# A change to a kernel

A Trainium2 kernel in raw Bass. Each change is traced through the code before it is run; then its result is given, and at the end why.

## The inputs

From the reference program:

~~~python
kernel_name = 'mk_seq_postln_d1_jaxref_r4_b46bf4'
~~~

The reference program's inputs, by name, type and shape:

~~~text
L0_attn_x: float32 [2, 2048, 256]
L0_attn_w_qkv: float32 [768, 256]
L0_attn_w_o: float32 [256, 256]
L0_attn_ln1_g: float32 [256]
L0_attn_ln1_b: float32 [256]
L0_attn_ln2_g: float32 [256]
L0_attn_ln2_b: float32 [256]
L0_attn_mlp_w1: float32 [1024, 256]
L0_attn_mlp_b1: float32 [1024]
L0_attn_mlp_w2: float32 [256, 1024]
L0_attn_mlp_b2: float32 [256]
L0_ffn_wqkv: float32 [2, 256, 1536]
L0_ffn_q_scale: float32 [2, 64]
L0_ffn_k_scale: float32 [2, 64]
L0_ffn_wo: float32 [2, 512, 256]
L0_ffn_ln_g: float32 [2, 256]
L0_ffn_ln_b: float32 [2, 256]
L0_ffn_w1: float32 [2, 256, 1364]
L0_ffn_b1: float32 [2, 1364]
L0_ffn_w2: float32 [2, 682, 256]
L0_ffn_b2: float32 [2, 256]
~~~

## The kernel

This version passes the check below. Parts that the changes do not touch are left out, as marked.

~~~python
from contextlib import ExitStack
import concourse.bass as bass
import numpy as np
from concourse import mybir
F32 = mybir.dt.float32
F32R = mybir.dt.float32r
ALU = mybir.AluOpType
ACT = mybir.ActivationFunctionType
AX = mybir.AxisListType
P = 128
B, SEQ, D = 2, 2048, 256
TOK = B * SEQ
NCH = TOK // P
U = 4
ITERS = NCH // U
KD = D // P
GT = 4 * P
NGRP = TOK // GT
LAYERS = 2
EPS = 1e-5
RING = 4
SPLIT = 8
MASKED = -1.0e30
BIG = 3.0e38
# ... lines 25 to 38 left out
    def head(self, p, i):
        row, tiles = p % self.HPT, 2 * (p // self.HPT)
        return (tiles + i) * self.HPT + row
ATT_A = Attention(heads=16, dim=16, rows=48, row_step=64, ahead=1)
ATT_B = Attention(heads=8, dim=64, rows=64, row_step=64, ahead=2)
class Mlp:
    def __init__(self, hidden, tile, gated):
        self.H, self.FT, self.gated = hidden, tile, gated
        self.NF = -(-hidden // tile)
        self.rows = [min(tile, hidden - tile * f) for f in range(self.NF)]
        self.IN = hidden * (2 if gated else 1)
        self.WCOLS = KD * self.IN + self.NF * D
MLP_A = Mlp(4 * D, P, False)
MLP_B = Mlp(int(D * 4 * 2 / 3), 114, True)
WA = max(ATT_A.WCOLS, ATT_B.WCOLS)
WM = max(MLP_A.WCOLS, MLP_B.WCOLS)
def build(nc, io):
    x_state = nc.dram_tensor("x_state", ((LAYERS + 1) * TOK, D), F32, kind="Internal").ap()
    x_state_sh = nc.dram_tensor("x_state_sh", ((LAYERS + 1) * (TOK + P), P), F32, kind="Internal").ap()
    x_mid = nc.dram_tensor("x_mid", (TOK, D), F32, kind="Internal").ap()
    x_mid_sh = nc.dram_tensor("x_mid_sh", (TOK + P, P), F32, kind="Internal").ap()
    ctx = ExitStack()
    with ctx:
        def sbuf(name, shape, dt=F32, at=ctx):
            return at.enter_context(nc.sbuf_tensor(name, shape, dt))
        def sem(name):
            return ctx.enter_context(nc.semaphore(name))
        bank = [ctx.enter_context(nc.psum_tensor(f"bank{i}", [P, 512], F32)) for i in range(8)]
# ... lines 67 to 137 left out
        hid = [sbuf(f"hid{i}", [P, GT], at=m_ctx) for i in range(RING)]
# ... lines 139 to 150 left out
        def sems(prefix, names):
            return {n: sem(f"{prefix}_{n}") for n in names.split()}
# ... lines 153 to 158 left out
        SA = sems("a", " ".join(n for n in att_names.split() if n not in
                                "k_proj q_squared k_squared norm2_part norm2_ready rnorm_ready rope_ready q_parts k_parts q_rot k_rot".split()))
        SB = sems("b", " ".join(n for n in att_names.split() if n not in
# ... lines 162 to 165 left out
        MA = sems("ma", " ".join(n for n in mlp_names.split() if n not in ("hid_ready", "u_lo_pool", "out_store")))
        MB = sems("mb", mlp_names)
        def next_mlp(c):
            return MLP_A if c is ATT_A else MLP_B
        def wait_apart(eng, *waits):
            values = [(s, v if isinstance(v, int) else eng.snap(v)) for s, v in waits]
            for _, v in values:
                if not isinstance(v, int):
                    eng.lower_val(v)
            eng.wait_ge(consts_set, 1)
            for s, v in values:
                eng.wait_ge(s, v)
# ... lines 178 to 191 left out
        def load_attention_weights(sp, which, splits):
            if splits is not None:
                sp.wait_ge(wm_split, splits * SPLIT)
            sp.dma_start(w_raw[:, 0:which.shape[-1]], which).then_inc(wa_loaded, 16)
        def load_mlp_weights(sp, which, splits):
            sp.wait_ge(wa_split, splits * SPLIT)
            sp.dma_start(w_raw[:, 0:which.shape[-1]], which).then_inc(wm_loaded, 16)
        def sp_attention(sp, c, S, layer):
            gated = c is ATT_B
            def load(n_local, slot):
                rows = bass.ds(n_local * P, P) if not isinstance(n_local, int) else slice(n_local * P, n_local * P + P)
                if c is ATT_A:
                    sp.dma_start(x_in[:, slot, 0:2, :].rearrange("p a d -> p (a d)"),
                                 io["x"][rows, :]).then_inc(S[f"load{slot}"], 16)
                    return
                srow = bass.ds(layer * TOK + n_local * P, P)
                hrow = bass.ds(layer * (TOK + P) + n_local * P, P)
                s = S[f"load{slot}"]
                sp.dma_start(x_in[:, slot, 0:3:2, :], x_state[srow, :].rearrange("p (a d) -> p a d", a=2)).then_inc(s, 16)
                sp.dma_start(x_in[:, slot, 1, :], x_state_sh[hrow, :]).then_inc(s, 16)
                sp.dma_start(rope_in[:, slot, :], io["rope"][rows, :]).then_inc(s, 16)
# ... lines 213 to 258 left out
        def sp_mlp(sp, c, S, layer, opening=False):
            def token_rows(ap, start, cols=slice(0, D)):
                r = bass.ds(start, GT) if not isinstance(start, int) else slice(start, start + GT)
                return ap[r, cols].rearrange("(c p) d -> p c d", p=P)
            def load_old(t_local, slot):
                sp.dma_start(g_old[slot][:], token_rows(io["x"] if c is MLP_A else x_state, t_local * GT)).then_inc(
                    S[f"old{slot}"], 16)
            def load(t_local, slot):
                s = S[f"load{slot}"]
                halves = [g_in[slot][:, :, i, :] for i in range(3)]
                if c is MLP_A:
                    sp.dma_start(g_in[slot][:, :, 0:2, :].rearrange("p c a d -> p c (a d)"),
                                 token_rows(x_mid, t_local * GT)).then_inc(s, 16)
                    return
                sp.dma_start(halves[0], token_rows(x_mid, t_local * GT, slice(0, P))).then_inc(s, 16)
                sp.dma_start(halves[1], token_rows(x_mid_sh, t_local * GT, slice(0, P))).then_inc(s, 16)
                sp.dma_start(halves[2], token_rows(x_mid, t_local * GT, slice(P, D))).then_inc(s, 16)
# ... lines 276 to 341 left out
        def product3(out, a_hi, a_lo, b_hi, b_lo, first, last):
            nc.tensor.matmul(out, a_hi, b_hi, start=first, stop=False)
            nc.tensor.matmul(out, a_hi, b_lo, start=False, stop=False)
            return nc.tensor.matmul(out, a_lo, b_hi, start=False, stop=last)
        def pe_attention(pe, c, S, layer):
# ... lines 347 to 369 left out
            def transpose_x(m, slot):
                if c is ATT_A:
                    pe.wait_ge(S["z_ready"], m + 1)
                    src = z[:, :]
                else:
                    pe.wait_ge(S[f"load{slot}"], load_count(c, m, slot))
                    src = x_in[:, slot, 0:2, :].rearrange("p a d -> p (a d)")
                for k in range(KD):
                    mm = nc.tensor.transpose(work[1][:, k * P:k * P + P], src[:, k * P:k * P + P], ident[:])
                mm.then_inc(S["xt_ready"], 1)
            def transpose_tiles(bank_, source, tile0, done):
                for i in range(4):
                    mm = nc.tensor.transpose(bank_[:, i * P:i * P + P], source[:, (tile0 + i) * P:(tile0 + i + 1) * P],
                                             ident[:])
                mm.then_inc(done, 1)
            def transpose_stack(n, part):
                if part == 0:
                    pe.wait_ge(S["qk_lo"], 2 * n + 2)
                elif part == 1:
                    pe.wait_ge(S["v_copied"], n + 1)
                else:
                    pe.wait_ge(S["kt_copied"], n * 2 + (part - 1))
                src = (k_stack if part < 2 else q_stack)[:].rearrange("p h s d -> p (h s d)").bitcast(F32)
                transpose_tiles(work[1 + part % 2], src, 4 * (part % 2), S["kt_ready" if part < 2 else "qt_ready"])
            def transpose_qk(n, projected):
                for i, (rotated, squared, done) in enumerate((("q_rot", "q_squared", "qt_ready"),
                                                              ("k_rot", "k_squared", "kt_ready"))):
                    if projected is not None:
                        pe.wait_ge(S[squared], projected + 1)
                    pe.wait_ge(S[rotated], n + 1)
                    transpose_tiles(work[1 + i], rot[i], 0, S[done])
# ... lines 401 to 414 left out
            def transpose_probs(g, p):
                pe.wait_ge(S["probs_ready"], g * c.NP + (p + 1))
                for i in range(4):
                    mm = nc.tensor.transpose(probs_t[p % 2][:, i * P:i * P + P], probs[p % 2][:, i * P:i * P + P],
                                             ident[:])
                mm.then_inc(S["pt_ready"], 1)
            def value_pair(g, e, p):
                by, k, per = evacuator(c, p)
                pe.wait_ge(S[by], g * per + (k + 1))
                for hh in range(2):
                    h = c.head(p, hh)
                    cols = slice(h * c.DH, h * c.DH + c.DH)
                    for blk, slot in ((0, (e - 1) % U), (1, e)):
                        i = 2 * hh + blk
                        mm = nc.tensor.matmul(heads_out[:, cols], pt[p % 2][:, i * P:i * P + P], v_tok[slot][:, cols],
                                              start=(blk == 0), stop=(blk == 1))
                mm.then_inc(S["pv_done"], 1)
            def output(g, more):
                pe.wait_ge(S["o_ready"], g + 1)
                if more[2] and c is ATT_B:
                    pe.wait_ge(S["v_copied"], g + 3)
                for k in range(c.KO):
                    mm = nc.tensor.transpose(work[0][:, k * P:k * P + P], o_tok[:, k * P:k * P + P], ident[:])
                mm.then_inc(S["ot_ready"], 1)
            def out_project(g):
                pe.wait_ge(S["o_hi"], g + 1)
                pe.wait_ge(S["o_lo"], g + 1)
                for k in range(c.KO):
                    mm = product3(work[0][:, 0:D], o_hi[:, k * P:k * P + P], o_lo[:, k * P:k * P + P],
                                  wo_hi[:, k, :], wo_lo[:, k, :], k == 0, k == c.KO - 1)
                mm.then_inc(S["wo_ready"], 1)
# ... lines 446 to 463 left out
            def step_a(g, e, j, g_local, more):
                for p in range(c.NP):
# ... lines 466 to 470 left out
                    if more[1]:
                        if p < 2:
                            project(g + 1, p)
                        elif p < 6:
                            transpose_stack(g + 1, p - 2)
                    if p == 0:
# ... lines 477 to 479 left out
                    else:
                        if p == 1 and more[-1]:
                            pe.wait_ge(S["o_ready"], g)
                        value_pair(g, e, p - 1)
                    if p == 2 and more[-1]:
                        output(g - 1, more)
                    if p == 4 and more[-1]:
                        out_project(g - 1)
                    if p == 6 and more[2]:
                        transpose_x(g + 2, (e + 2) % U)
                if not more[1]:
# ... lines 491 to 494 left out
            def step(g, e, j, g_local, more):
                n = g + c.AHEAD
                for p in range(c.NP):
                    transpose_probs(g, p)
                    if p + 2 < c.NP:
                        score_pair(g, e, p + 2)
                    if more[2] and p < 3:
                        project(n, p)
                    if p == 0:
# ... lines 504 to 510 left out
                    score_pair(g + 1, (e + 1) % U, 0)
                output(g, more)
                if more[1]:
                    score_pair(g + 1, (e + 1) % U, 1)
                if more[c.AHEAD + 1]:
                    transpose_x(n + 1, (e + c.AHEAD + 1) % U)
                if not more[1]:
                    pe_mlp(pe, next_mlp(c), MB, layer, opening=True)
                out_project(g)
            attention_loop(pe, c, layer, prologue, step_a if c is ATT_A else step)
            pe.wait_ge(S["y_ready"], NCH if layer is None else layer * NCH + NCH)
        def load_count(c, n, slot):
            per = 16 if c is ATT_A else 48
            return (n - slot) * (per // U) + per
        def evacuator(c, p):
            if c is ATT_A:
                return ("pt_dve", p // 2, 4) if p % 2 == 0 else ("pt_act", p // 2, 4)
            return ("pt_dve", 0, 1) if p == 0 else ("pt_act", p - 1, 3)
        def pe_mlp(pe, c, S, layer, opening=False):
            w1_hi = wm_hi[:, 0:KD * c.IN].rearrange("p (k n) -> p k n", k=KD)
            w1_lo = wm_lo[:, 0:KD * c.IN].rearrange("p (k n) -> p k n", k=KD)
            w2_hi = wm_hi[:, KD * c.IN:c.WCOLS].rearrange("p (k n) -> p k n", k=c.NF)
            w2_lo = wm_lo[:, KD * c.IN:c.WCOLS].rearrange("p (k n) -> p k n", k=c.NF)
            h_banks, xt_banks = bank[0:4], bank[4:6]
            y_banks = [bank[6:8], bank[2:4]]
            def transpose_z(t):
                pe.wait_ge(S["z_ready"], t + 1)
                for k in range(KD):
                    for i in range(4):
                        mm = nc.tensor.transpose(xt_banks[k][:, i * P:i * P + P], g_z[:, i, k * P:k * P + P], ident[:])
                mm.then_inc(S["xt_ready"], 1)
            def hidden(t, f, steady):
                r = c.rows[f]
                if c.gated:
                    if f >= 2:
                        pe.wait_ge(S["hid_ready"], t * c.NF + (f - 1))
                    elif f == 1 and steady:
                        pe.wait_ge(S["y_added"], t * 4)
                    targets = [(h_banks[(2 * f) % 4], c.H + f * c.FT), (h_banks[(2 * f + 1) % 4], f * c.FT)]
                else:
                    if f >= 4:
                        pe.wait_ge(S["gate_ready"], t * c.NF + (f - 3))
                    elif f == 2 and steady:
                        pe.wait_ge(S["y_added"], t * 4)
                    targets = [(h_banks[f % 4], f * c.FT)]
                for out, c0 in targets:
                    for k in range(KD):
                        mm = product3(out[0:r, :], w1_hi[:, k, c0:c0 + r], w1_lo[:, k, c0:c0 + r],
                                      g_h_hi[:, k, :], g_h_lo[:, k, :], k == 0, k == KD - 1)
                    mm.then_inc(S["in_ready"], 1)
            def down(t, half):
                for f in range(c.NF):
                    r = c.rows[f]
                    if half == 0:
                        pe.wait_ge(S["u_hi"], t * c.NF + (f + 1))
                        if c.gated:
                            pe.wait_ge(S[["u_lo_dve", "u_lo_pool"][f % 2]], t * 3 + (f // 2 + 1))
                        else:
                            pe.wait_ge(S["u_lo_dve"], t * c.NF + (f + 1))
                    for i in range(2):
                        ch = 2 * half + i
                        mm = product3(y_banks[half][i][:, 0:D], u_hi[0:r, f, ch * P:ch * P + P], u_lo[0:r, f, ch * P:ch * P + P],
                                      w2_hi[0:r, f, :], w2_lo[0:r, f, :], f == 0, f == c.NF - 1)
                mm.then_inc(S["y_ready"], 1)
            def group(t, more, steady=True):
                pe.wait_ge(S["h_hi"], t + 1)
                pe.wait_ge(S["h_lo"], t + 1)
                for f in range(c.NF):
                    hidden(t, f, steady)
                if more:
                    transpose_z(t + 1)
                down(t, 0)
                down(t, 1)
# ... lines 584 to 593 left out
        def _(pe):
            pe.wait_ge(consts_loaded, 16)
            pe_attention(pe, ATT_A, SA, None)
            pe_mlp(pe, MLP_A, MA, None)
            with pe.Fori(0, LAYERS) as layer:
                pe_attention(pe, ATT_B, SB, layer)
                pe_mlp(pe, MLP_B, MB, layer)
        def piece(cols, i):
            w = -(-cols // SPLIT)
            return slice(i * w, min(cols, i * w + w))
        def pieces_of_step(c, j, e):
            if not isinstance(j, int) or j < ITERS - 1:
                return []
            n = 4 if c is ATT_A else 3
            return list(range(n * e, min(SPLIT, n * e + n)))
        def split_low(eng, engine, lo, hi, hi_done, done, cols, i, before):
            eng.wait_ge(hi_done, before * SPLIT + (i + 1))
            at = piece(cols, i)
            engine.tensor_tensor(lo[:, at], w_raw[:, at], hi[:, at].bitcast(F32), ALU.subtract).then_inc(done, 1)
        def dve_attention(v, c, S, layer):
# ... lines 614 to 616 left out
            def heads(ap, n=None):
                return ap.rearrange("p (h d) -> p h d", d=c.DH)
            def layer_norm_stats(m, slot):
                v.wait_ge(S[f"load{slot}"], load_count(c, m, slot))
                nc.vector.bn_stats(stats[:], x_in[:, slot, 0:2, :].rearrange("p a d -> p (a d)")).then_inc(S["ln_stats"], 1)
                wait_apart(v, (S["ln_stats"], m + 1))
                nc.vector.bn_aggr(mean_var[:], stats[:]).then_inc(S["ln_aggr"], 1)
                v.wait_ge(S["ln_aggr"], m + 1)
                nc.vector.tensor_scalar_add(var_eps[:], mean_var[:, 1:2], EPS).then_inc(S["ln_var"], 1)
            def normalize(m, slot):
                v.wait_ge(S["ln_rstd"], m + 1)
                nc.vector.tensor_scalar(z[:], x_in[:, slot, 0:2, :].rearrange("p a d -> p (a d)"), mean_var[:, 0:1], rstd[:], ALU.subtract,
                                        ALU.mult).then_inc(S["z_ready"], 1)
            def h_transposed(m):
                v.wait_ge(S["xt_ready"], m + 1)
                if c is ATT_A:
                    for k in range(KD):
                        ins = nc.vector.tensor_scalar(h32[:, k * P:k * P + P], work[1][:, k * P:k * P + P],
                                                      vec_a[:, k:k + 1], vec_a[:, 2 + k:3 + k], ALU.mult, ALU.add)
                    ins.then_inc(S["h32_ready"], 1)
                else:
                    v.wait_ge(S["h_hi"], m + 1)
                    nc.vector.tensor_tensor(h_lo[:], work[1][:, 0:D], h_hi[:].bitcast(F32),
                                            ALU.subtract).then_inc(S["h_lo"], 1)
            def split_qk_low(n):
                v.wait_ge(S["qk_hi"], 2 * n + 2)
                q_src = work[1][:, 0:256].rearrange("p (h d) -> p h d", d=c.DH)
                k_src = work[1][:, 256:512].rearrange("p (h d) -> p h d", d=c.DH)
                nc.vector.scalar_tensor_tensor(q_stack[:, :, 2, :], q_src, c.DH ** -0.5, q_stack[:, :, 0, :].bitcast(F32),
                                               ALU.mult, ALU.subtract).then_inc(S["qk_lo"], 1)
                nc.vector.tensor_tensor(k_stack[:, :, 1, :], k_src, k_stack[:, :, 0, :].bitcast(F32),
                                        ALU.subtract).then_inc(S["qk_lo"], 1)
            def norms(n, i):
                v.wait_ge(S[["q_squared", "k_squared"][i]], n + 1)
                nc.vector.tensor_reduce(norm2[:, 8 * i:8 * i + 8], heads(squares[i][:]), AX.X,
                                        ALU.add).then_inc(S["norm2_part"], 1)
                if i == 1:
                    v.wait_ge(S["norm2_part"], 2 * n + 2)
                    nc.vector.tensor_scalar_max(norm2c[:], norm2[:], 1e-24).then_inc(S["norm2_ready"], 1)
            def rotate_q(n):
                v.wait_ge(S["rope_ready"], n + 1)
                v.wait_ge(S["q_squared"], n + 1)
                rotate(nc.vector, 0, S["q_parts"])
                v.wait_ge(S["q_parts"], 4 * n + 3)
                nc.vector.tensor_tensor(cos_part[0][:], cos_part[0][:], squares[0][:], ALU.add).then_inc(S["q_parts"], 1)
            def scale_rotated(n):
                for i, summed, done in ((0, "q_parts", "q_rot"), (1, "k_parts", "k_rot")):
                    v.wait_ge(S[summed], 4 * n + 4)
                    v.wait_ge(S["rnorm_ready"], n + 1)
                    r = rnorm[:, 8 * i:8 * i + 8].unsqueeze(2).to_broadcast([P, c.NH, c.DH])
                    nc.vector.tensor_tensor(heads(rot[i][:]), heads(cos_part[i][:]), r, ALU.mult).then_inc(S[done], 1)
            def copy_q_t(n, half=0):
                v.wait_ge(S["qt_ready"], n * c.TB + (half + 1))
                q_t = q_t_a if c is ATT_A else q_t_b
                nc.vector.tensor_copy(q_t[:, 4 * half:4 * half + 4, :].rearrange("p t q -> p (t q)"),
                                      work[1 + half][:]).then_inc(S["qt_copied"], 1)
            def mask_pair(g, e, p, it=None, first=False):
                waits = [(S["scores_ready"], g * c.NP + (p + 1))]
# ... lines 675 to 686 left out
            def copy_probs(g, p):
                by, k, per = evacuator(c, p)
                if by != "pt_dve":
                    return
                v.wait_ge(S["pt_ready"], g * c.NP + (p + 1))
                if p >= 2:
                    v.wait_ge(S["pv_done"], g * c.NP + (p - 1))
                nc.vector.tensor_copy(pt[p % 2][:], probs_t[p % 2][:]).then_inc(S["pt_dve"], 1)
            def normalize_heads(g, e):
                v.wait_ge(S["pv_done"], g * c.NP + c.NP)
                nc.vector.reciprocal(inv_sum[:, 0:c.NH], row_sum[:, e % 2, 0:c.NH]).then_inc(S["inv_ready"], 1)
                v.wait_ge(S["inv_ready"], g + 1)
                r = inv_sum[:, 0:c.NH].unsqueeze(2).to_broadcast([P, c.NH, c.DH])
                nc.vector.tensor_tensor(heads(o_tok[:, 0:c.OC]), heads(heads_out[:, 0:c.OC]), r,
                                        ALU.mult).then_inc(S["o_ready"], 1)
            def split_o(g):
                v.wait_ge(S["ot_ready"], g + 1)
                v.wait_ge(S["o_hi"], g + 1)
                nc.vector.tensor_tensor(o_lo[:, 0:c.OC], work[0][:, 0:c.OC], o_hi[:, 0:c.OC].bitcast(F32),
                                        ALU.subtract).then_inc(S["o_lo"], 1)
            def add_residual(g, e):
                v.wait_ge(S["wo_ready"], g + 1)
                per = 16 if c is ATT_A else 32
                v.wait_ge(S[f"store{e % 2}"], (g - e % 2) * (per // 2) + per)
                res = x_in[:, e, 0:2, :] if c is ATT_A else x_in[:, e, 0:3:2, :]
                nc.vector.tensor_tensor(y_out[:, e % 2, :].rearrange("p (a d) -> p a d", a=2),
                                        work[0][:, 0:D].rearrange("p (a d) -> p a d", a=2), res,
                                        ALU.add).then_inc(S["y_ready"], 1)
            def make_mask0(j):
                src = mask0_prev[:, j, :] if isinstance(j, int) else \
                    mask0_prev[:, bass.ds(j, 1), :].rearrange("p a k -> p (a k)")
                nc.vector.tensor_copy(mask0[:, 0:P], src).then_inc(S["mask0_ready"], 1)
            def prologue(base):
                v.wait_ge(S["params"], 64 if layer is None else layer * 64 + 64)
# ... lines 721 to 817 left out
        def rotate(engine, i, done):
            x = qk[i][:].rearrange("p (h d) -> p h d", d=64)
            half = 32
            def table(a, lo, hi):
                return rope[:, a, lo:hi].unsqueeze(1).to_broadcast([P, 8, hi - lo])
            engine.tensor_tensor(cos_part[i][:].rearrange("p (h d) -> p h d", d=64), x, table(2 * i, 0, 64),
                                 ALU.mult).then_inc(done, 1)
            s = squares[i][:].rearrange("p (h d) -> p h d", d=64)
            engine.tensor_tensor(s[:, :, 0:half], x[:, :, half:64], table(2 * i + 1, 0, half), ALU.mult).then_inc(done, 1)
            engine.tensor_tensor(s[:, :, half:64], x[:, :, 0:half], table(2 * i + 1, half, 64), ALU.mult).then_inc(done, 1)
        def m_load_count(c, t, slot):
            per = 16 if c is MLP_A else 48
            return (t - slot) * (per // 2) + per
        def dve_mlp(v, c, S, layer, opening=None):
            vec = vec_a if c is MLP_A else vec_b
            g0c = 4 if c is MLP_A else 0
            def ln_in(slot, i):
                return g_in[slot][:, i, 0:2, :].rearrange("p a d -> p (a d)")
            def norm_stats(t, slot):
                v.wait_ge(S[f"load{slot}"], m_load_count(c, t, slot))
                for i in range(4):
                    ins = nc.vector.bn_stats(g_stats[:, i, :], ln_in(slot, i))
                ins.then_inc(S["stats"], 1)
                wait_apart(v, (S["stats"], t + 1))
                for i in range(4):
                    ins = nc.vector.bn_aggr(g_mv[:, i, :], g_stats[:, i, :])
                ins.then_inc(S["aggr"], 1)
                v.wait_ge(S["aggr"], t + 1)
                nc.vector.tensor_scalar_add(g_ve[:], g_mv[:, :, 1], EPS).then_inc(S["var"], 1)
            def normalize(t, slot):
                v.wait_ge(S["rstd"], t + 1)
                for i in range(4):
                    ins = nc.vector.tensor_scalar(g_z[:, i, :], ln_in(slot, i), g_mv[:, i, 0:1],
                                                  g_rstd[:, i:i + 1], ALU.subtract, ALU.mult)
                ins.then_inc(S["z_ready"], 1)
            def gain_bias(t):
                v.wait_ge(S["xt_ready"], t + 1)
                for k in range(KD):
                    nc.vector.tensor_scalar(g_h32[:, k, :], bank[4 + k][:], vec[:, g0c + k:g0c + k + 1],
                                            vec[:, g0c + 2 + k:g0c + 3 + k], ALU.mult, ALU.add).then_inc(S["h32_ready"], 1)
            def value(t, f):
                r = c.rows[f]
                v.wait_ge(S["in_ready"], t * (2 * c.NF) + (2 * f + 2))
                v.wait_ge(S["gate_ready"], t * c.NF + (f + 1))
                if f >= RING:
                    v.wait_ge(S["u_hi"], t * c.NF + (f - RING + 1))
                    v.wait_ge(S[["u_lo_dve", "u_lo_pool"][f % 2]], t * 3 + ((f - RING) // 2 + 1))
                nc.vector.scalar_tensor_tensor(hid[f % RING][0:r, :], bank[(2 * f + 1) % 4][0:r, :], vec[0:r, 4 + f:5 + f],
                                               gate[f % RING][0:r, :], ALU.add, ALU.mult).then_inc(S["hid_ready"], 1)
            def low(t, f):
                r = c.rows[f]
                src = hid if c.gated else gate
                v.wait_ge(S["u_hi"], t * c.NF + (f + 1))
                if c.gated:
                    v.wait_ge(S["hid_ready"], t * c.NF + (f + 1))
                nc.vector.tensor_tensor(u_lo[0:r, f, :], src[f % RING][0:r, :], u_hi[0:r, f, :].bitcast(F32),
                                        ALU.subtract).then_inc(S["u_lo_dve"], 1)
            def second_product(t, slot):
                v.wait_ge(S["res_ready"], t + 1)
                if c is MLP_B:
                    v.wait_ge(S["store"], t * 32 + 32)
                for i in range(4):
                    if i % 2 == 0:
                        v.wait_ge(S["y_ready"], t * 2 + (i // 2 + 1))
                    y = bank[(6, 7, 2, 3)[i]]
                    nc.vector.tensor_tensor(g_new[:, i, :], y[:, 0:D], g_sum[slot][:, i, :],
                                            ALU.add).then_inc(S["y_added"], 1)
                v.wait_ge(S["y_added"], t * 4 + 4)
                v.wait_ge(S[f"old{slot}"], (t - slot) * 8 + 16)
                nc.vector.tensor_tensor(g_sum[slot][:], g_new[:], g_old[slot][:], ALU.add).then_inc(S["f_sum"], 1)
            def finish_stats(t, slot):
                v.wait_ge(S["f_sum"], t + 1)
                for i in range(4):
                    ins = nc.vector.bn_stats(f_stats[:, i, :], g_sum[slot][:, i, :])
                ins.then_inc(S["f_stats"], 1)
                wait_apart(v, (S["f_stats"], t + 1))
                for i in range(4):
                    ins = nc.vector.bn_aggr(f_mv[:, i, :], f_stats[:, i, :])
                ins.then_inc(S["f_aggr"], 1)
                v.wait_ge(S["f_aggr"], t + 1)
                nc.vector.tensor_scalar_add(f_ve[:], f_mv[:, :, 1], EPS).then_inc(S["f_var"], 1)
            def finish(t, slot):
                if c is MLP_A:
                    v.wait_ge(S["store"], t * 32 + 32)
                else:
                    v.wait_ge(S["out_store"], t * 16 + 16)
                v.wait_ge(S["f_rstd"], t + 1)
                for i in range(4):
                    ins = nc.vector.tensor_scalar(g_fin[:, i, :], g_sum[slot][:, i, :], f_mv[:, i, 0:1],
                                                  f_rstd[:, i:i + 1], ALU.subtract, ALU.mult)
                ins.then_inc(S["fin_ready"], 1)
            def group(t, slot, more, steady=True):
                for f in range(c.NF):
                    if c.gated:
                        value(t, f)
                        if f % 2 == 0:
                            low(t, f)
                    else:
                        low(t, f)
                    if f == 0 and steady:
                        finish_stats(t - 1, 1 - slot)
                    if f == 1 and steady:
                        finish(t - 1, 1 - slot)
                    if f == 2 and more:
                        norm_stats(t + 1, 1 - slot)
                    if f == 4 and more:
                        normalize(t + 1, 1 - slot)
                if more:
                    gain_bias(t + 1)
                second_product(t, slot)
            base = 0 if layer is None else v.snap(layer * NGRP)
            if opening == 0:
                norm_stats(base, 0)
            if opening == 1:
                normalize(base, 0)
            if opening == 2:
                v.wait_ge(S["params"], 16 if layer is None else layer * 32 + 32)
                gain_bias(base)
            if opening is not None:
                return
            group(base, 0, True, False)
            with v.Fori(0, NGRP // 2 - 1) as i:
                t0 = v.snap(i * 2 + 1) if layer is None else v.snap(layer * NGRP + i * 2 + 1)
                for e in range(2):
                    group(t0 + e, 1 - e, True)
            group(base + (NGRP - 1), 1, False)
            finish_stats(base + (NGRP - 1), 1)
            finish(base + (NGRP - 1), 1)
        @block.vector
        def _(v):
            nc.vector.memset(zero_row[:], 0.0)
            nc.vector.memset(minus_half[:], -0.5).then_inc(consts_set, 1)
            dve_attention(v, ATT_A, SA, None)
            dve_mlp(v, MLP_A, MA, None)
            with v.Fori(0, LAYERS) as layer:
                dve_attention(v, ATT_B, SB, layer)
                dve_mlp(v, MLP_B, MB, layer)
        def split_high(a, hi, loaded, hi_done, cols, i, before):
            a.wait_ge(loaded, before * 16 + 16)
            at = piece(cols, i)
            nc.scalar.activation(hi[:, at], w_raw[:, at], ACT.Copy).then_inc(hi_done, 1)
        def act_attention(a, c, S, layer):
# ... lines 960 to 963 left out
            def split_mlp_high(i):
                split_high(a, wm_hi, wm_loaded, wm_hi_done, next_mlp(c).WCOLS, i,
                           0 if layer is None else layer + 1)
            def h_high(m):
                if c is ATT_A:
                    a.wait_ge(S["h32_ready"], m + 1)
                    nc.scalar.activation(h_hi[:], h32[:], ACT.Copy).then_inc(S["h_hi"], 1)
                else:
                    a.wait_ge(S["xt_ready"], m + 1)
                    nc.scalar.activation(h_hi[:], work[1][:, 0:D], ACT.Copy).then_inc(S["h_hi"], 1)
            def copy_qkv(n, slot, part, steady=True):
                if c is ATT_A:
                    if part == 0:
                        a.wait_ge(S["q_proj"], n + 1)
                        for i, scale, out in ((0, c.DH ** -0.5, q_stack[:, :, 0:2, :]), (1, 1.0, k_stack[:, :, 0:3:2, :])):
                            src = work[1][:, i * 256:i * 256 + 256].rearrange("p (h d) -> p h d", d=c.DH)
                            nc.scalar.activation(out, src.unsqueeze(2).to_broadcast([P, c.NH, 2, c.DH]), ACT.Copy,
                                                 scale=scale).then_inc(S["qk_hi"], 1)
                    elif part == 1:
                        a.wait_ge(S["v_proj"], n + 1)
                        nc.scalar.activation(v_tok[slot][:, 0:c.OC], work[2][:, 0:c.OC], ACT.Copy).then_inc(S["v_copied"], 1)
# ... lines 985 to 992 left out
                else:
                    a.wait_ge(S["v_proj"], n + 1)
                    nc.scalar.activation(v_tok[slot][:], work[0][:], ACT.Copy).then_inc(S["v_copied"], 1)
            def copy_k_t(n, slot, half=0):
                a.wait_ge(S["kt_ready"], n * c.TB + (half + 1))
                src = work[(1 + half) if c is ATT_A else 2][:].rearrange("p (t q) -> p t q", q=P)
                rows = slice(4 * half, 4 * half + 4)
                if slot == U - 1:
                    nc.scalar.activation(k_t[:, rows, 0:P], src, ACT.Copy)
                nc.scalar.activation(k_t[:, rows, (slot + 1) * P:(slot + 2) * P], src, ACT.Copy).then_inc(S["kt_copied"], 1)
            def exponentials(g, e, p, first=False):
                a.wait_ge(S["masked_ready"], g * c.NP + (p + 1))
                if p >= 2 or not first:
                    a.wait_ge(S["pt_ready"], g * c.NP + (p - 1))
                for hh in range(2):
                    h = c.head(p, hh)
                    cols = slice(hh * 256, hh * 256 + 256)
                    ins = nc.scalar.activation(probs[p % 2][:, cols], masked[p % 2][:, cols], ACT.Exp,
                                               bias=neg_max[:, h:h + 1], scale=-1.0, accum_out=row_sum[:, e % 2, h:h + 1])
                ins.then_inc(S["probs_ready"], 1)
            def copy_probs(g, p):
                by, k, per = evacuator(c, p)
                if by != "pt_act":
                    return
                a.wait_ge(S["pt_ready"], g * c.NP + (p + 1))
                if p >= 2:
                    a.wait_ge(S["pv_done"], g * c.NP + (p - 1))
                nc.scalar.activation(pt[p % 2][:], probs_t[p % 2][:], ACT.Copy).then_inc(S["pt_act"], 1)
            def o_high(g):
                a.wait_ge(S["ot_ready"], g + 1)
                nc.scalar.activation(o_hi[:, 0:c.OC], work[0][:, 0:c.OC], ACT.Copy).then_inc(S["o_hi"], 1)
# ... lines 1024 to 1042 left out
            def step_a(g, e, j, g_local, more):
                ns = (e + 1) % U
                for p in range(c.NP):
                    copy_probs(g, p)
                    if p + 2 < c.NP:
                        exponentials(g, e, p + 2)
                    elif more[1]:
                        exponentials(g + 1, ns, p + 2 - c.NP)
                    if more[1]:
                        if p < 2:
                            copy_qkv(g + 1, ns, p)
                        elif p < 4:
                            copy_k_t(g + 1, ns, p - 2)
                    if p == 2 and more[-1]:
                        o_high(g - 1)
                    if 2 <= p < 2 + len(pieces_of_step(c, j, e)):
                        split_mlp_high(pieces_of_step(c, j, e)[p - 2])
                    if p == 6 and more[2]:
                        h_high(g + 2)
                if not more[1]:
                    o_high(g)
                    act_mlp(a, next_mlp(c), MA, layer, opening=True)
            def step(g, e, j, g_local, more):
                n, ns = g + 2, (e + 2) % U
                for p in range(c.NP):
                    copy_probs(g, p)
                    if p + 2 < c.NP:
                        exponentials(g, e, p + 2)
                    if more[2] and p < 3:
                        copy_qkv(n, ns, p)
                    if p < len(pieces_of_step(c, j, e)):
# ... lines 1074 to 1079 left out
                if more[3]:
                    h_high(g + 3)
                if more[1]:
                    exponentials(g + 1, e + 1, 1)
                else:
                    act_mlp(a, next_mlp(c), MB, layer, opening=True)
            attention_loop(a, c, layer, prologue, step_a if c is ATT_A else step)
        def act_mlp(a, c, S, layer, opening=False):
            vec, b0 = (vec_a, 8) if c is MLP_A else (vec_b, 10)
            def h_high(t):
                a.wait_ge(S["h32_ready"], t * KD + KD)
                nc.scalar.activation(g_h_hi[:], g_h32[:], ACT.Copy).then_inc(S["h_hi"], 1)
            def gates(t, f):
                r = c.rows[f]
                if c.gated:
                    a.wait_ge(S["in_ready"], t * (2 * c.NF) + (2 * f + 1))
                    if f >= RING:
                        a.wait_ge(S["hid_ready"], t * c.NF + (f - RING + 1))
                    src = bank[(2 * f) % 4]
                else:
                    a.wait_ge(S["in_ready"], t * c.NF + (f + 1))
                    if f >= RING:
                        a.wait_ge(S["u_lo_dve"], t * c.NF + (f - RING + 1))
                    src = bank[f % 4]
                nc.scalar.activation(gate[f % RING][0:r, :], src[0:r, :], ACT.Gelu,
                                     bias=vec[0:r, b0 + f:b0 + f + 1]).then_inc(S["gate_ready"], 1)
            def high(t, f):
                r = c.rows[f]
                src = hid if c.gated else gate
                a.wait_ge(S["hid_ready"] if c.gated else S["gate_ready"], t * c.NF + (f + 1))
                if f == 0:
                    pass
                nc.scalar.activation(u_hi[0:r, f, :], src[f % RING][0:r, :], ACT.Copy).then_inc(S["u_hi"], 1)
            def group(t, more, splits=False):
                gates(t, 0)
                for f in range(c.NF):
                    if f + 1 < c.NF:
                        gates(t, f + 1)
                    high(t, f)
                    for i in range(2 * f, min(SPLIT, 2 * f + 2)) if splits else []:
                        split_high(a, wa_hi, wa_loaded, wa_hi_done, ATT_B.WCOLS, i, 1 if layer is None else layer + 2)
                if more:
                    h_high(t + 1)
# ... lines 1123 to 1131 left out
        def _(a):
            act_attention(a, ATT_A, SA, None)
            act_mlp(a, MLP_A, MA, None)
            with a.Fori(0, LAYERS) as layer:
                act_attention(a, ATT_B, SB, layer)
                act_mlp(a, MLP_B, MB, layer)
        def pool_attention(pool, c, S, layer):
            def set_start(base):
                wait_apart(pool, (S["load0"], 16 if layer is None else layer * (48 * ITERS) + 48))
                if c is ATT_B:
                    nc.gpsimd.memset(k_t_b[:, :, 0:P], 0.0).then_inc(S["phase_set"], 1)
                else:
                    nc.gpsimd.memset(q_stack[:].rearrange("p h s d -> p (h s d)").bitcast(F32), 0.0)
                    nc.gpsimd.memset(k_stack[:].rearrange("p h s d -> p (h s d)").bitcast(F32), 0.0).then_inc(
                        S["phase_set"], 1)
                nc.gpsimd.memset(v_tok[U - 1][:], 0.0).then_inc(S["phase_set"], 1)
            def inverse_std(m):
                pool.wait_ge(S["ln_var"], m + 1)
                nc.gpsimd.tensor_tensor(rstd[:], var_eps[:], minus_half[:, 0:1], ALU.pow).then_inc(S["ln_rstd"], 1)
            def h_low(m):
                pool.wait_ge(S["h_hi"], m + 1)
                nc.gpsimd.tensor_tensor(h_lo[:], h32[:], h_hi[:].bitcast(F32), ALU.subtract).then_inc(S["h_lo"], 1)
            def tables(n, slot, steady):
                pool.wait_ge(S[f"load{slot}"], load_count(c, n, slot))
                if steady:
                    pool.wait_ge(S["q_parts"], 4 * n)
                    pool.wait_ge(S["k_parts"], 4 * n)
                nc.gpsimd.tensor_tensor(rope[:].rearrange("p a d -> p (a d)"), rope_in[:, slot, :],
                                        rope_scale[:].rearrange("p a d -> p (a d)"), ALU.mult).then_inc(S["rope_ready"], 1)
            def rotate_k(n, steady):
                if steady:
                    pool.wait_ge(S["k_rot"], n)
                pool.wait_ge(S["rope_ready"], n + 1)
                pool.wait_ge(S["k_squared"], n + 1)
                pool.wait_ge(S["norm2_part"], 2 * n + 2)
                rotate(nc.gpsimd, 1, S["k_parts"])
                pool.wait_ge(S["norm2_ready"], n + 1)
                nc.gpsimd.tensor_tensor(rnorm[:], norm2c[:], minus_half[:], ALU.pow).then_inc(S["rnorm_ready"], 1)
                pool.wait_ge(S["k_parts"], 4 * n + 3)
                nc.gpsimd.tensor_tensor(cos_part[1][:], cos_part[1][:], squares[1][:], ALU.add).then_inc(S["k_parts"], 1)
# ... lines 1172 to 1184 left out
            def step(g, e, j, g_local, more):
                if c is ATT_A:
                    if more[2]:
                        inverse_std(g + 2)
                        h_low(g + 2)
                elif more[2]:
                    tables(g + 2, (e + 2) % U, True)
                    rotate_k(g + 2, True)
                for i in pieces_of_step(c, j, e):
                    split_low(pool, nc.gpsimd, wm_lo, wm_hi, wm_hi_done, wm_split,
                              next_mlp(c).WCOLS, i, 0 if layer is None else layer + 1)
            attention_loop(pool, c, layer, prologue, step)
        def pool_mlp(pool, c, S, layer):
            def inverse_std(t):
                pool.wait_ge(S["var"], t + 1)
                nc.gpsimd.tensor_tensor(g_rstd[:], g_ve[:], minus_half[:, 0:4], ALU.pow).then_inc(S["rstd"], 1)
            def h_low(t):
                pool.wait_ge(S["h_hi"], t + 1)
                nc.gpsimd.tensor_tensor(g_h_lo[:], g_h32[:], g_h_hi[:].bitcast(F32), ALU.subtract).then_inc(S["h_lo"], 1)
            def residual(t, slot, steady):
                pool.wait_ge(S[f"load{slot}"], m_load_count(c, t, slot))
                if steady:
                    pool.wait_ge(S["fin_ready"], t - 1)
                src = g_in[slot][:, :, 0:2, :] if c is MLP_A else g_in[slot][:, :, 0:3:2, :]
                for i in range(2):
                    half = slice(i * P, i * P + P)
                    ins = nc.gpsimd.tensor_tensor(g_sum[slot][:, :, half], src[:, :, i, :],
                                                  row_b2[:, half].unsqueeze(1).to_broadcast([P, 4, P]), ALU.add)
                ins.then_inc(S["res_ready"], 1)
            def low(t, f):
                r = c.rows[f]
                pool.wait_ge(S["u_hi"], t * c.NF + (f + 1))
                nc.gpsimd.tensor_tensor(u_lo[0:r, f, :], hid[f % RING][0:r, :], u_hi[0:r, f, :].bitcast(F32),
                                        ALU.subtract).then_inc(S["u_lo_pool"], 1)
            def inverse_std_behind(t):
                pool.wait_ge(S["f_var"], t + 1)
                nc.gpsimd.tensor_tensor(f_rstd[:], f_ve[:], minus_half[:, 0:4], ALU.pow).then_inc(S["f_rstd"], 1)
            def group(t, slot, more, before=True, steady=True):
                if before:
                    inverse_std_behind(t - 1)
                if c.gated:
                    low(t, 1)
                    low(t, 3)
                if more:
                    inverse_std(t + 1)
                residual(t, slot, steady)
                if c.gated:
                    low(t, 5)
                if more:
                    h_low(t + 1)
            base = 0 if layer is None else pool.snap(layer * NGRP)
            inverse_std(base)
            h_low(base)
            pool.wait_ge(S["params"], 16 if layer is None else layer * 32 + 32)
            group(base, 0, True, False, False)
            group(base + 1, 1, True, True, False)
            with pool.Fori(0, NGRP // 2 - 2) as i:
                t0 = pool.snap(i * 2 + 2) if layer is None else pool.snap(layer * NGRP + i * 2 + 2)
                for e in range(2):
                    group(t0 + e, e, True)
            group(base + (NGRP - 2), 0, True)
            for i in range(SPLIT):
                split_low(pool, nc.gpsimd, wa_lo, wa_hi, wa_hi_done, wa_split, ATT_B.WCOLS, i,
                          1 if layer is None else layer + 2)
            group(base + (NGRP - 1), 1, False)
            inverse_std_behind(base + (NGRP - 1))
        @block.gpsimd
        def _(pool):
            pool_attention(pool, ATT_A, SA, None)
            pool_mlp(pool, MLP_A, MA, None)
            with pool.Fori(0, LAYERS) as layer:
                pool_attention(pool, ATT_B, SB, layer)
                pool_mlp(pool, MLP_B, MB, layer)
def contraction_tiles(w, tile=P):
    k, n = w.shape
    tiles = -(-k // tile)
    out = np.zeros((P, tiles, n), np.float32)
    for i in range(tiles):
        part = w[i * tile:(i + 1) * tile]
        out[:part.shape[0], i] = part
    return out.reshape(P, tiles * n)
def columns(*vectors_and_tiles):
    cols = []
    for vec, tile in vectors_and_tiles:
        for i in range(0, len(vec), tile):
            col = np.zeros(P, np.float32)
            col[:len(vec[i:i + tile])] = vec[i:i + tile]
            cols.append(col)
    out = np.zeros((P, 16), np.float32)
    out[:, :len(cols)] = np.stack(cols, 1)
    return out
def window_masks(first_key):
    q, k = np.arange(P)[:, None], np.arange(2 * P)[None, :]
    full = np.where((k >= q + first_key) & (k <= q + P), 0.0, MASKED).astype(np.float32)
    first = np.repeat(full[:, None, :P], ITERS, 1)
    first[:, ::ITERS // B] = MASKED
    return full, np.ascontiguousarray(first)
def rope_tables():
    dim, window, qk_scale = ATT_B.DH, P, 8.0
    half = np.arange(0, dim, 2, dtype=np.float32)
    inv_freq = (np.float32(1.0) / np.float32(10000.0) ** (half / np.float32(dim))).astype(np.float32)
    t = np.arange(SEQ, dtype=np.float32)
    freqs = t[:, None] * inv_freq[None, :]
    cos, sin = np.cos(freqs), np.sin(freqs)
    base = ((half + np.float32(0.4 * dim)) / np.float32(1.4 * dim)).astype(np.float32)
    power = ((t - SEQ // 2) / np.float32(window // 2)).astype(np.float32)
    scale = np.power(base[None, :], power[:, None]).astype(np.float32)
# ... lines 1292 to 1294 left out
    return np.tile(np.concatenate(parts, 1).astype(np.float32), (B, 1))
def kernel(L0_attn_x, L0_attn_w_qkv, L0_attn_w_o, L0_attn_ln1_g, L0_attn_ln1_b, L0_attn_ln2_g, L0_attn_ln2_b,
# ... lines 1297 to 1307 left out
    def swap(s):
        return np.concatenate([s[ATT_B.DH // 2:], s[:ATT_B.DH // 2]])
    H = MLP_B.H
# ... lines 1311 to 1332 left out
    for name, arr in data.items():
        arrays[f"in_{name}"] = np.ascontiguousarray(arr)
        io[name] = nc.dram_tensor(f"in_{name}", arrays[f"in_{name}"].shape, F32, kind="ExternalInput").ap()
    io["out"] = nc.dram_tensor("out_x", (TOK, D), F32, kind="ExternalOutput").ap()
# ... lines 1337 to 1340 left out
~~~

## The check

Each version is built for the chip and then run in the instruction-level simulator with its race detector on. The run must end, and the outputs must be finite and agree with the reference within bounds. A version can fail by a data race, a semaphore race, a deadlock, NaN or inf, wrong values, a read of memory that it has not written, or a refusal by the build. The simulator fills memory that was never written with NaN and refuses most reads of bytes that still belong to an earlier tile. The race detector takes semaphore waits and drains, with what follows from them, as order. Queue order serves between TensorE's matmuls and transposes, except in the row-tile case below; on another engine it does not order a compute instruction's write after an earlier compute instruction's read, whatever the distance. It also counts as data races, when nothing orders them, two engines on one PSUM bank and 32-partition quadrant, reads included; two matmuls from different row tiles of one tiling mode into one bank and quadrant; and two Pool instructions in which different Q7 cores both read or both write the same 16 partitions, the cores being counted from each operand's start partition. A wait on an engine's compute instruction covers its earlier compute instructions. Most reads of SBUF or PSUM bytes last written under another tensor's name are refused, padding included.

## Change 1, to the kernel above

~~~diff
--- before.py
+++ after.py
@@ -526,12 +526,15 @@
             if c is ATT_A:
                 return ("pt_dve", p // 2, 4) if p % 2 == 0 else ("pt_act", p // 2, 4)
             return ("pt_dve", 0, 1) if p == 0 else ("pt_act", p - 1, 3)
+        HIDDEN_BANKS = (0, 1, 6, 7, 2, 3)
+        def hidden_bank(c, f, part=0):
+            return bank[HIDDEN_BANKS[(2 * f + part if c.gated else f) % 6]]
         def pe_mlp(pe, c, S, layer, opening=False):
             w1_hi = wm_hi[:, 0:KD * c.IN].rearrange("p (k n) -> p k n", k=KD)
             w1_lo = wm_lo[:, 0:KD * c.IN].rearrange("p (k n) -> p k n", k=KD)
             w2_hi = wm_hi[:, KD * c.IN:c.WCOLS].rearrange("p (k n) -> p k n", k=c.NF)
             w2_lo = wm_lo[:, KD * c.IN:c.WCOLS].rearrange("p (k n) -> p k n", k=c.NF)
-            h_banks, xt_banks = bank[0:4], bank[4:6]
+            xt_banks = bank[4:6]
             y_banks = [bank[6:8], bank[2:4]]
             def transpose_z(t):
                 pe.wait_ge(S["z_ready"], t + 1)
@@ -541,24 +544,23 @@
                 mm.then_inc(S["xt_ready"], 1)
             def hidden(t, f, steady):
                 r = c.rows[f]
+                per = 2 if c.gated else 1
+                if per * f >= 6:
+                    pe.wait_ge(S["hid_ready" if c.gated else "gate_ready"], t * c.NF + (f - 6 // per + 1))
+                elif per * f in (2, 4) and steady:
+                    pe.wait_ge(S["y_added"], t * 4 - (4 - per * f))
                 if c.gated:
-                    if f >= 2:
-                        pe.wait_ge(S["hid_ready"], t * c.NF + (f - 1))
-                    elif f == 1 and steady:
-                        pe.wait_ge(S["y_added"], t * 4)
-                    targets = [(h_banks[(2 * f) % 4], c.H + f * c.FT), (h_banks[(2 * f + 1) % 4], f * c.FT)]
-                else:
-                    if f >= 4:
-                        pe.wait_ge(S["gate_ready"], t * c.NF + (f - 3))
-                    elif f == 2 and steady:
-                        pe.wait_ge(S["y_added"], t * 4)
-                    targets = [(h_banks[f % 4], f * c.FT)]
+                    targets = [(hidden_bank(c, f, 0), c.H + f * c.FT), (hidden_bank(c, f, 1), f * c.FT)]
+                else:
+                    targets = [(hidden_bank(c, f), f * c.FT)]
                 for out, c0 in targets:
                     for k in range(KD):
                         mm = product3(out[0:r, :], w1_hi[:, k, c0:c0 + r], w1_lo[:, k, c0:c0 + r],
                                       g_h_hi[:, k, :], g_h_lo[:, k, :], k == 0, k == KD - 1)
                     mm.then_inc(S["in_ready"], 1)
             def down(t, half):
+                if half == 0 and c.gated:
+                    pe.wait_ge(S["hid_ready"], t * c.NF + 5)
                 for f in range(c.NF):
                     r = c.rows[f]
                     if half == 0:
@@ -862,7 +864,7 @@
                 if f >= RING:
                     v.wait_ge(S["u_hi"], t * c.NF + (f - RING + 1))
                     v.wait_ge(S[["u_lo_dve", "u_lo_pool"][f % 2]], t * 3 + ((f - RING) // 2 + 1))
-                nc.vector.scalar_tensor_tensor(hid[f % RING][0:r, :], bank[(2 * f + 1) % 4][0:r, :], vec[0:r, 4 + f:5 + f],
+                nc.vector.scalar_tensor_tensor(hid[f % RING][0:r, :], hidden_bank(c, f, 1)[0:r, :], vec[0:r, 4 + f:5 + f],
                                                gate[f % RING][0:r, :], ALU.add, ALU.mult).then_inc(S["hid_ready"], 1)
             def low(t, f):
                 r = c.rows[f]
@@ -914,16 +916,15 @@
                             low(t, f)
                     else:
                         low(t, f)
-                    if f == 0 and steady:
-                        finish_stats(t - 1, 1 - slot)
-                    if f == 1 and steady:
-                        finish(t - 1, 1 - slot)
-                    if f == 2 and more:
+                    if f == 1 and more:
                         norm_stats(t + 1, 1 - slot)
-                    if f == 4 and more:
+                    if f == 3 and more:
                         normalize(t + 1, 1 - slot)
                 if more:
                     gain_bias(t + 1)
+                if steady:
+                    finish_stats(t - 1, 1 - slot)
+                    finish(t - 1, 1 - slot)
                 second_product(t, slot)
             base = 0 if layer is None else v.snap(layer * NGRP)
             if opening == 0:
@@ -1095,12 +1096,11 @@
                     a.wait_ge(S["in_ready"], t * (2 * c.NF) + (2 * f + 1))
                     if f >= RING:
                         a.wait_ge(S["hid_ready"], t * c.NF + (f - RING + 1))
-                    src = bank[(2 * f) % 4]
                 else:
                     a.wait_ge(S["in_ready"], t * c.NF + (f + 1))
                     if f >= RING:
                         a.wait_ge(S["u_lo_dve"], t * c.NF + (f - RING + 1))
-                    src = bank[f % 4]
+                src = hidden_bank(c, f)
                 nc.scalar.activation(gate[f % RING][0:r, :], src[0:r, :], ACT.Gelu,
                                      bias=vec[0:r, b0 + f:b0 + f + 1]).then_inc(S["gate_ready"], 1)
             def high(t, f):
@@ -1220,18 +1220,19 @@
                 pool.wait_ge(S["f_var"], t + 1)
                 nc.gpsimd.tensor_tensor(f_rstd[:], f_ve[:], minus_half[:, 0:4], ALU.pow).then_inc(S["f_rstd"], 1)
             def group(t, slot, more, before=True, steady=True):
-                if before:
-                    inverse_std_behind(t - 1)
                 if c.gated:
                     low(t, 1)
-                    low(t, 3)
                 if more:
                     inverse_std(t + 1)
+                if c.gated:
+                    low(t, 3)
                 residual(t, slot, steady)
                 if c.gated:
                     low(t, 5)
                 if more:
                     h_low(t + 1)
+                if before:
+                    inverse_std_behind(t - 1)
             base = 0 if layer is None else pool.snap(layer * NGRP)
             inverse_std(base)
             h_low(base)
~~~

### Trace

1. Hunks, in order.
- PE adds `HIDDEN_BANKS = (0, 1, 6, 7, 2, 3)` and `hidden_bank`, and drops `h_banks`.
- `hidden` gets new reuse waits on `hid_ready`/`gate_ready` and on `y_added`.
- `down` gets a `hid_ready` wait for the gated case only.
- DVE `value` reads `hidden_bank(c, f, 1)`.
- DVE `group` moves `norm_stats`/`normalize` earlier, and `finish_stats`/`finish` after `gain_bias`.
- ACT `gates` reads `hidden_bank(c, f)`.
- Pool `group` reorders `inverse_std`, `low(t, 3)` and `inverse_std_behind`.

2. Bank map. MLP_A has NF = 1024/128 = 8: f = 0..7 land on banks 0, 1, 6, 7, 2, 3, 0, 1. MLP_B has H = 682 and NF = 6 (five tiles of 114, one of 112): pairs (0,1), (6,7), (2,3), (0,1), (6,7), (2,3). The writer, `value` and `gates` use one function, so they agree. Part 0 is the gate and part 1 the value, as in `targets`. Output banks stay `[bank[6:8], bank[2:4]]`, so hidden tiles now share 6 and 7 with `down` half 0.

3. Does `hidden` of group t overwrite y sums of t-1? `second_product` reads 6, 7, 2, 3 in that order, one `y_added` each. At `per * f == 2` the wait is 4t-2 = 4(t-1)+2, so banks 6 and 7 have been read; at 4 it is 4t, so 2 and 3 have. For t = 1 these are 2 and 4. MLP_A's f = 3 and 5 follow those waits on the PE queue. Both counts fit.

4. Reuse inside a group. MLP_A f = 6 waits `gate_ready` 8t+1 and f = 7 waits 8t+2: the gate reads of banks 0 and 1 are over. MLP_B f = 3, 4, 5 wait `hid_ready` 6t+1, 6t+2, 6t+3, and `value` itself waits for the gate of its f. Covered on both engines.

5. The first group has `steady` false. PE has waited for attention's last `y_ready`, which covers earlier DVE reads; `o_hi`, waited in `out_project`, covers ACT reads before it. The attention bank map is left out, but nothing printed leaves a reader of bank 6 or 7 behind those waits.

6. `down` half 0, gated: the wait is `hid_ready` 6t+5, that is `value(t, 4)`, the last reader of bank 7. It waited `gate_ready` for f = 4, the last reader of bank 6. Half 1 (banks 2, 3, last used by f = 5) follows the half-0 loop, whose final `u_hi` wait is 6t+6. Ordered.

7. `down` half 0, MLP_A: no such wait. At f = 0 it waits `u_hi` 8t+1 and `u_lo_dve` 8t+1, then writes banks 6 and 7 with `start` true. Which gate reads does that cover? ACT issues `gates(t, 0)`, then per f `gates(t, f + 1)` before `high(t, f)`. So `u_hi` 8t+1 covers gates 0 and 1 only. `gates(t, 2)` reads bank 6 and `gates(t, 3)` bank 7. The earlier PE waits (`gate_ready` 8t+2 at most) do not reach them either.

8. Could another path close it? With `more`, `transpose_z(t + 1)` stands before `down` and waits `z_ready` t+2. DVE issues `normalize(t+1)` at f = 3 after `low(t, 3)`, which waited `u_hi` 8t+4; that follows gates 0 to 4 on ACT. So for every group but the last, gates 2 and 3 are ordered before `down`.

9. The last MLP_A group, t = 7 (NGRP = 4096/512 = 8): DVE runs `group(base + (NGRP - 1), 1, False)`, so no `z_ready` 9 is made and PE cannot wait for one; PE's loop tail is left out, but its `group` is printed and skips `transpose_z` when `more` is false. PE then goes from `hidden(7, 7)`, whose wait is `gate_ready` 58, to `down(7, 0)` with `u_hi` 57 and `u_lo_dve` 57. Gate f = 2 is `gate_ready` 59, gate f = 3 is 60. `low(7, 0)` on DVE waits only `u_hi` 57, so it adds no order. The first `product3` into bank 6 and the Gelu read of bank 6 are unordered, on the same quadrants. The Trainium skill's PSUM page says a TensorE write against a ScalarE access in one bank and quadrant collides and must be guarded by a semaphore. The old `down` used banks 6 and 7, which no hidden tile held.

10. DVE reorder: can `g_sum[slot]` be overwritten too early? `residual(t)` waits `fin_ready` t-1, so `finish(t-2)`, which ran in group t-1, has read the same slot. `finish(t-1)` reads the other slot before `residual(t+1)`, which waits `fin_ready` t. Closed.

11. Pool order against DVE: `inverse_std(t+1)` waits `var` from `norm_stats` at f = 1. In MLP_B `low(t, 3)` follows it and needs `u_hi` of f = 3, whose `value` comes after `norm_stats`. `normalize` at f = 3 needs `rstd`, which Pool can give after `low(t, 1)`. `h_low(t+1)` needs `gain_bias`, issued before `finish_stats`; then `inverse_std_behind(t-1)` meets `f_var`, and `finish` gets `f_rstd`. No cycle in the printed lines.

12. `norm_stats(t+1)` now precedes `finish(t-1)`, so it needs load t+1 before `fin_ready` t. Whether SP issues that load before waiting for the store of t-1 is in left-out lines of `sp_mlp`; no guess is made.

13. Other reused buffers. `g_rstd` is rewritten after `var` t+2, issued behind `normalize(t)` on DVE. `g_z` is rewritten after `gain_bias(t)` waited for `xt_ready`. `f_rstd` is rewritten after `f_var`, issued behind the previous `finish`. No fault there.

14. Weighing: the unordered pair in step 9 follows from printed waits whatever the timing. A detector that counts waits as order should report a PSUM data race in the last MLP_A group. A load-order deadlock stays possible but rests on unseen lines, and wrong values would only follow from the same race. The forecast is a data race on banks 6 and 7.

Verdict before the run: it fails with a data race (chance of passing: 17 in 100).

### Result

The version failed with a data race.

~~~text
PsumBankConflict: PSUM bank conflict (core 0): PE WRITE(bank6) and the earlier Activation READ(bank6) both use PSUM bank 6, partitions 0-31, and nothing orders them: the earlier instruction is Activation instruction #1029 and engine PE is only synchronized with Activation instructions through #1028.
Prior Instruction I-8852 : ACT Activation wait:S[ma_in_ready]>=59 out=[dt.float32@gate2_set:[[512, 128], [1, 512]]] in=[dt.float32@bank6_set:[[512, 128], [1, 512]], dt.float32@vec_a_set+10:[[16, 128], [1, 1]], 1, 0] func=ActivationFunctionType.Gelu  update:S[ma_gate_ready]++1
Current Instruction I-3271 :  PE Matmult wait:S[ma_u_lo_dve]>=57 out=[dt.float32@bank6_set:[[512, 128], [1, 256]]] in=[dt.float32r@wm_hi_set+2048:[[4264, 128], [1, 256]], dt.float32r@u_hi_set:[[4096, 128], [1, 128]]] start_tensor_calc=True stop_tensor_calc=False tile_size=(128, 128) tile_position=(0, 0) 
~~~

## Trying a fix

Step 9 found it: Activation #1029 is the Gelu of f = 2 (`ma_in_ready` 59) on bank6; the PE matmul into bank6 holds only `ma_u_lo_dve` 57. A repair needs `gate_ready` t * 8 + 4 before half 0, which also covers bank 7.

~~~diff
--- before.py
+++ after.py
@@ -560,6 +560,6 @@
                     mm.then_inc(S["in_ready"], 1)
             def down(t, half):
-                if half == 0 and c.gated:
-                    pe.wait_ge(S["hid_ready"], t * c.NF + 5)
+                if half == 0:
+                    pe.wait_ge(S["hid_ready" if c.gated else "gate_ready"], t * c.NF + (5 if c.gated else 4))
                 for f in range(c.NF):
                     r = c.rows[f]
~~~

Gate reads of banks 6 and 7 are tiles 2 and 3, so `gate_ready` 8t + 4 orders both before half 0. Their matmuls are already issued, and these gates wait for nothing from `down`, so no cycle arises. Half 1 already follows `u_hi` 8t + 8. The gated count is unchanged. The remaining risk is the load order in left-out SP lines or a bank handover at a phase edge; a pass is the likelier result. Chance of passing: 85 in 100.

The patched version passed the check.

The run confirms that the wait on `gate_ready` orders the reads of banks 6 and 7 before `down` half 0, and shows no second fault; the patched version was not run on a chip. The patch cures the fault and adds order only in the last MLP_A group, since step 8 shows it present in the others. The wait `ma_u_lo_dve` 57 is the one printed on the matmul; PE had earlier also waited for `gate_ready` 58 and `u_hi` 57, and neither covers the gate of f = 2. Raising the first `u_hi` wait to 8t + 3 would serve too, because ACT issues `gates(t, 3)` before `high(t, 2)` (not run).

## Why change 1 failed

Two engines may touch one PSUM bank and quadrant only in an order that semaphores give; the PSUM page says that a TensorE write colliding with a ScalarE read there raises an error and gives wrong reads, so on a chip the run could end with that error and wrong gate values when the two overlap (not run). Before the change, hidden tiles kept to banks 0 to 3, away from 6 and 7, so `down` half 0 needed no wait for gate reads.

The trace in hindsight. The cause named was the right one. Step 9 decided it, and step 8 explains why groups 0 to 6 are covered, which fits the failure appearing at t = 7. Steps 5 and 12 touched left-out lines: the attention bank map and the load order in `sp_mlp`. The patched version passes with the moved `norm_stats`, so the load-order deadlock doubted in step 12 does not occur under the simulator; the same pass answers step 5 there.

To carry over. When a bank rotation brings tiles onto banks that a later output uses, find for each variant the wait that covers the last reader of every shared bank. Check the last loop trip separately, since a skipped prefetch can take away the wait that covered it.
